# A change to a kernel

A Trainium2 kernel in raw Bass. Each change is traced through the code before it is run; then its result is given, and at the end why.

## The inputs

From the reference program:

~~~python
kernel_name = 'mk_xattn_seq_d2_seqx_r8_2ecdf2'
~~~

The reference program's inputs, by name, type and shape:

~~~text
x: float32 [64, 128, 128]
ctx_1024: float32 [64, 77, 128]
mask_Bx1xSxS2_ff0: float32 [64, 1, 128, 77]
mask_1x1xSxS2_ff0: float32 [1, 1, 128, 77]
mask_1xSxS2_bk1: bool [1, 128, 77]
L0_xattn_ln1_w: float32 [128]
L0_xattn_ln2_w: float32 [128]
L0_xattn_Wq: float32 [128, 1024]
L0_xattn_Wk: float32 [128, 256]
L0_xattn_Wv: float32 [128, 256]
L0_xattn_Wo: float32 [1024, 128]
L0_xattn_Wgate: float32 [128, 512]
L0_xattn_Wup: float32 [128, 512]
L0_xattn_Wdown: float32 [512, 128]
L1_xattn_position_encoding: float32 [1, 512, 128]
L1_xattn_content_bias: float32 [16, 64]
L1_xattn_position_bias: float32 [16, 64]
L1_xattn_segment_encoding: float32 [2, 16, 64]
L1_xattn_segment_bias: float32 [16, 64]
L1_xattn_Wq: float32 [128, 16, 64]
L1_xattn_Wk: float32 [128, 16, 64]
L1_xattn_Wv: float32 [128, 16, 64]
L1_xattn_Wr: float32 [128, 16, 64]
L1_xattn_Wo: float32 [128, 16, 64]
L1_xattn_ln1_gamma: float32 [128]
L1_xattn_ln1_beta: float32 [128]
L1_xattn_W1: float32 [128, 512]
L1_xattn_b1: float32 [512]
L1_xattn_W2: float32 [512, 128]
L1_xattn_b2: float32 [128]
L1_xattn_ln2_gamma: float32 [128]
L1_xattn_ln2_beta: float32 [128]
~~~

## The kernel

This version passes the check below. Parts that the changes do not touch are left out, as marked.

~~~python
from contextlib import ExitStack
import concourse.bass as bass
from concourse import mybir
F32 = mybir.dt.float32
U8 = mybir.dt.uint8
ALU = mybir.AluOpType
ACT = mybir.ActivationFunctionType
AX = mybir.AxisListType
B, S, C, H = 64, 128, 77, 128
NH, D = 16, 64
CC = NH // 2
GKV = 4
FF = 512
FC = FF // 128
J = S + C - 1
CW1 = C + 1
VW = D + 1
# ... lines 18 to 23 left out
def at_least(eng, sem, value):
    if isinstance(value, int) and value <= 0:
        return
    eng.wait_ge(sem, value)
def upto_last(count):
    return min(count, B) if isinstance(count, int) else count
# ... lines 30 to 35 left out
def by_pairs(eng, first, end, step):
    with eng.Fori(first // 2, end // 2) as half:
        for k in range(2):
            step(2 * half + (first % 2 + k), (first + k) % 2)
# ... lines 40 to 43 left out
def layer0(nc, d, x1T, ident, ps, halfneg):
    with ExitStack() as ctx:
# ... lines 46 to 53 left out
        wd = sb("wd", [128, FC, H])
# ... lines 55 to 57 left out
        XC = [sb(f"XC{p}", [128, 2, H]) for p in range(2)]
        XT = [sb(f"XT{p}", [128, S]) for p in range(2)]
        CT = [sb(f"CT{p}", [128, C]) for p in range(2)]
# ... lines 61 to 65 left out
        rstd = [sb(f"rstd{p}", [128, 2]) for p in range(2)]
# ... lines 67 to 70 left out
        VA = [sb(f"VA{p}", [C, GKV, VW]) for p in range(2)]
        QA = sb("QA", [128, NH, D])
        QB = sb("QB", [128, NH, D])
        QT = sb("QT", [128, CC, S])
# ... lines 75 to 81 left out
        XP = sb("XP", [128, H])
# ... lines 83 to 90 left out
        HT = sb("HT", [128, FC, S])
# ... lines 92 to 99 left out
        q_parts, q_roped, k_parts, k_roped = sem("q_parts"), sem("q_roped"), sem("k_parts"), sem("k_roped")
        qt_ready, kt_ready, qt_out, kt_out = sem("qt_ready"), sem("kt_ready"), sem("qt_out"), sem("kt_out")
        s_ready, s_masked, s_max, s_centred, p_ready = (sem(n) for n in ("s_ready", "s_masked", "s_max", "s_centred", "p_ready"))
        pt_ready, pt_out, pt_out_v = sem("pt_ready"), sem("pt_out"), sem("pt_out_v")
        pv_ready, sum_inv, a_ready = sem("pv_ready"), sem("sum_inv"), sem("a_ready")
        at_ready, at_out, wo_ready, xp_ready = sem("at_ready"), sem("at_out"), sem("wo_ready"), sem("xp_ready")
        sq2_ready, mean2_ready, rstd2_ready, hn_ready = (sem(n) for n in ("sq2_ready", "mean2_ready", "rstd2_ready", "hn_ready"))
        hnt_ready, hnt_out, gate_ready, up_ready = (sem(n) for n in ("hnt_ready", "hnt_out", "gate_ready", "up_ready"))
        tanh_ready, silu_ready, ht_ready = sem("tanh_ready"), sem("silu_ready"), sem("ht_ready")
        down_ready, x1t_out = sem("down_ready"), sem("x1t_out")
# ... lines 110 to 112 left out
        def _(sp):
            def load(b, p):
# ... lines 115 to 120 left out
                sp.dma_start(XT[p][:, :], d["xT"][b, :, :]).then_inc(x_in[p], 16)
                sp.dma_start(CT[p][:, :], d["ctxT"][:, b, :]).then_inc(x_in[p], 16)
# ... lines 123 to 133 left out
            sp.dma_start(wd[:, :, :], d["wd"]).then_inc(w_in, 16)
# ... lines 135 to 140 left out
            by_pairs(sp, 2, B, both)
        @block.tensor
        def _(pe):
            def project(f, p):
                at_least(pe, x_in[p], 40 * (f - p) + 80)
                at_least(pe, s_masked, 2 * f)
                for k in range(2):
                    mm = nc.tensor.matmul(ps[:, k, :], XT[p][:, :], wq[:, k * 512:(k + 1) * 512], start=True, stop=True)
                mm.then_inc(q_ready, 1)
            def project_kv(f, p):
                at_least(pe, xp_ready, f - 1)
# ... lines 152 to 158 stand in the diff
                for g, bank in enumerate((3, 4, 5, 7)):
                    for n in range(4 * g, 4 * g + 4):
                        mm = nc.tensor.transpose(ps[0:C, bank, (n % 4) * S:(n % 4 + 1) * S], P[:, n, :], ident[:, :])
                    mm.then_inc(pt_ready, 1)
            def transpose_normed(e):
                pe.wait_ge(hn_ready, e + 1)
                nc.tensor.transpose(ps[:, 6, 0:S], HN[:, :], ident[:, :]).then_inc(hnt_ready, 1)
            def gate_up(e):
                pe.wait_ge(hnt_out, e + 1)
                for k in range(FC):
                    mm = nc.tensor.matmul(ps[:, 6, k * S:(k + 1) * S], wgu[:, k * 128:(k + 1) * 128], HNT[:, :],
                                          start=True, stop=True)
                mm.then_inc(gate_ready, 1)
                at_least(pe, pt_out_v, upto_last(e + 2))
                for k in range(FC):
                    mm = nc.tensor.matmul(ps[:, 7, k * S:(k + 1) * S], wgu[:, FF + k * 128:FF + (k + 1) * 128], HNT[:, :],
                                          start=True, stop=True)
                mm.then_inc(up_ready, 1)
            def weigh_values(m, p):
                pe.wait_ge(pt_out, 3 * (m + 1))
                pe.wait_ge(pt_out_v, m + 1)
                for k, (a, z) in enumerate(BANKS):
                    for n in range(a, z):
                        g = n // 4
# ... lines 183 to 210 stand in the diff
                                                  KT[64 * u:64 * u + 64, k, :], start=True, stop=True)
                    mm.then_inc(s_ready, 1)
            def transpose_attn(m):
                pe.wait_ge(a_ready, 3 * (m + 1))
                for k in range(2):
                    for c in range(4 * k, 4 * k + 4):
                        mm = nc.tensor.transpose(ps[:, 3 + k, (c % 4) * S:(c % 4 + 1) * S],
                                                 A[:, c * 128:(c + 1) * 128], ident[:, :])
# ... lines 219 to 227 stand in the diff
                    mm = nc.tensor.matmul(ps[:, 2, 0:H], AT[:, c, :], wo[:, c, :], start=(c == 0), stop=(c == CC - 1))
                mm.then_inc(wo_ready, 1)
            def step(t, p, front=True, mid=True, end=True):
# ... lines 231 to 252 stand in the diff
            pe.wait_ge(w_scaled, 3)
            step(-1, 1, mid=False, end=False)
            step(0, 0, end=False)
            step(1, 1)
            step(2, 0)
            by_pairs(pe, 3, B - 1, step)
# ... lines 259 to 261 left out
        def _(act):
            def kv_evict(f, p):
# ... lines 264 to 267 left out
                nc.scalar.activation(KS[:, :], ps[0:C, 2, 0:GKV * D], ACT.Copy, scale=rstd[p][0:C, 1:2])
                nc.scalar.activation(VA[p][:, :, 0:D], ps[0:C, 2, GKV * D:].rearrange("c (g d) -> c g d", g=GKV),
                                     ACT.Copy, scale=rstd[p][0:C, 1:2]).then_inc(kv_out, 1)
            def probs_evict(m):
                for g, bank in enumerate((3, 4, 5)):
# ... lines 273 to 275 left out
                    nc.scalar.copy(PT[:, 4 * g:4 * g + 4, :], ps[0:C, bank, :].rearrange("c (n q) -> c n q", n=4)).then_inc(pt_out, 1)
            def normed_evict(e):
                act.wait_ge(hnt_ready, e + 1)
                at_least(act, up_ready, e)
                nc.scalar.copy(HNT[:, :], ps[:, 6, 0:S]).then_inc(hnt_out, 1)
            def tanh(e):
# ... lines 282 to 294 stand in the diff
                    nc.scalar.activation(P[:, 8 * k:8 * k + 8, :], P[:, 8 * k:8 * k + 8, :], ACT.Exp).then_inc(p_ready, 1)
            def attn_evict(m):
                at_least(act, wo_ready, m)
                for k in range(2):
                    act.wait_ge(at_ready, 2 * m + k + 1)
# ... lines 300 to 320 stand in the diff
            step(-1, 1, mid=False, end=False)
            step(0, 0, end=False)
            step(1, 1)
            step(2, 0)
            by_pairs(act, 3, B - 1, step)
# ... lines 326 to 328 left out
        def _(dve):
            def mean_squares(f, p):
                at_least(dve, x_in[p], 40 * (f - p) + 80)
                at_least(dve, summed, f)
                nc.vector.tensor_tensor(sq[:, :, :], XC[p][:, :, :], XC[p][:, :, :], ALU.mult).then_inc(squared, 1)
                dve.wait_ge(squared, f + 1)
                nc.vector.tensor_reduce(ss[:, :], sq[:, :, :], AX.X, ALU.add).then_inc(summed, 1)
                dve.wait_ge(summed, f + 1)
                at_least(dve, rstd_ready, f)
                nc.vector.tensor_scalar(ms[:, :], ss[:, :], 1.0 / H, EPS0, ALU.mult, ALU.add).then_inc(mean_ready, 1)
            def scaled_rope(f, p):
                dve.wait_ge(rstd_ready, f + 1)
                at_least(dve, q_parts, f)
                nc.vector.tensor_scalar(rope_s[:, :], rope_q[:, :], rstd[p][:, 0:1], None, ALU.mult).then_inc(rope_s_ready, 1)
            def rope(f):
# ... lines 344 to 350 left out
                nc.vector.tensor_tensor(QB[:, :, D // 2:], q[:, :, 0:D // 2], bcast_mid(rope_s[:, D + D // 2:], NH),
                                        ALU.mult).then_inc(q_parts, 1)
            def probs_evict(m):
                dve.wait_ge(pt_ready, 4 * (m + 1))
                at_least(dve, pv_ready, m)
                nc.vector.tensor_copy(PT[:, 12:16, :], ps[0:C, 7, :].rearrange("c (n q) -> c n q", n=4)).then_inc(pt_out_v, 1)
            def silu(e):
                dve.wait_ge(tanh_ready, e + 1)
                at_least(dve, ht_ready, e)
                nc.vector.scalar_tensor_tensor(SG[:, :], TH[:, :], 1.0, ps[:, 6, :], ALU.add, ALU.mult).then_inc(silu_ready, 1)
                dve.wait_ge(silu_ready, e + 1)
                dve.wait_ge(up_ready, e + 1)
                at_least(dve, down_ready, e)
                nc.vector.tensor_tensor(HT[:, :, :].rearrange("p k q -> p (k q)"), SG[:, :], ps[:, 7, :], ALU.mult).then_inc(ht_ready, 1)
            def normalise(m):
                dve.wait_ge(pv_ready, m + 1)
                at_least(dve, a_ready, 3 * m)
                for k, (a, z) in enumerate(BANKS):
                    o = ps[:, 3 + k, 0:(z - a) * VW].rearrange("p (n d) -> p n d", d=VW)
                    nc.vector.reciprocal(RS[:, a:z].unsqueeze(2), o[:, :, D:VW]).then_inc(sum_inv, 1)
                at_least(dve, at_ready, 2 * m)
                for k, (a, z) in enumerate(BANKS):
                    o = ps[:, 3 + k, 0:(z - a) * VW].rearrange("p (n d) -> p n d", d=VW)
                    dve.wait_ge(sum_inv, 3 * m + k + 1)
                    nc.vector.tensor_tensor(A[:, a * D:z * D].rearrange("p (n d) -> p n d", d=D), o[:, :, 0:D],
                                            bcast_last(RS[:, a:z], D), ALU.mult).then_inc(a_ready, 1)
            def mask_max(f, p):
                at_least(dve, pt_ready, 4 * f)
                at_least(dve, s_centred, 2 * f)
                for k in range(2):
                    dve.wait_ge(s_ready, 2 * f + k + 1)
# ... lines 382 to 384 left out
                    nc.vector.tensor_tensor(P[:, 8 * k:8 * k + 8, :].rearrange("p (k n) c -> p k n c", k=2), sc, mk,
                                            ALU.add).then_inc(s_masked, 1)
                for k in range(2):
                    dve.wait_ge(s_masked, 2 * f + k + 1)
                    nc.vector.tensor_reduce(MX[:, 8 * k:8 * k + 8], P[:, 8 * k:8 * k + 8, :], AX.X, ALU.max).then_inc(s_max, 1)
            def residual_norm(m, p):
# ... lines 391 to 393 left out
                nc.vector.tensor_tensor(XP[:, :], ps[:, 2, 0:H], XR[p][:, :], ALU.add).then_inc(xp_ready, 1)
                dve.wait_ge(xp_ready, m + 1)
                nc.vector.tensor_tensor(sq2[:, :], XP[:, :], XP[:, :], ALU.mult).then_inc(sq2_ready, 1)
                dve.wait_ge(sq2_ready, 2 * m + 1)
                nc.vector.tensor_reduce(ss2[:, :], sq2[:, :], AX.X, ALU.add).then_inc(sq2_ready, 1)
                dve.wait_ge(sq2_ready, 2 * m + 2)
                nc.vector.tensor_scalar(ms2[:, :], ss2[:, :], 1.0 / H, EPS0, ALU.mult, ALU.add).then_inc(mean2_ready, 1)
# ... lines 401 to 403 left out
            def step(t, p, front=True, mid=True, end=True, more=True):
                if front:
                    rope(t + 1)
                if mid:
                    probs_evict(t)
                if end:
                    silu(t - 1)
                if mid:
                    normalise(t)
                if front:
                    mask_max(t + 1, 1 - p)
                    if more:
                        mean_squares(t + 2, p)
                if mid:
                    residual_norm(t, p)
                if front and more:
                    scaled_rope(t + 2, p)
            for p in range(2):
                last = nc.vector.memset(XC[p][:, :, :], 0.0)
            last.then_inc(pads, 1)
            for p in range(2):
                last = nc.vector.memset(VA[p][:, :, :], 1.0)
# ... lines 426 to 475 left out
            def step(t, p, front=True, mid=True, more=True):
                if front:
                    rope_keys(t + 1)
                    rope_sum(t + 1)
                    centre(t + 1)
                    if more:
                        rstd_x(t + 2, p)
                if mid:
                    rstd_mlp(t)
# ... lines 485 to 494 left out
def prepare1(nc, d, t, ident, ones, ps):
    MT, GM, WT, U, DW, DC, ctxT = t["MT"], t["GM"], t["WT"], t["U"], t["DW"], t["DC"], t["ctxT"]
# ... lines 497 to 633 left out
def position_terms(nc, t, bd, x1T, ps):
    GM, WT, U = t["GM"], t["WT"], t["U"]
    with ExitStack() as ctx:
# ... lines 637 to 643 left out
        stored = [sem(f"stored{p}") for p in range(2)]
# ... lines 645 to 650 left out
        def _(act):
            def step(k, p):
                at_least(act, g_ready, 3 * (k - 1))
                nc.scalar.copy(xq[p][:, :, :], x1T[:, :, bass.ds(2 * k, 2)].rearrange("p b s -> p s b")).then_inc(xq_ready, 1)
            loop(act, step)
        @block.tensor
        def _(pe):
            def step(k, p):
                pe.wait_ge(xq_ready, k + 1)
                at_least(pe, w_added, 3 * (k - 1))
                for g, (a, z) in enumerate(BANKS):
                    nc.tensor.matmul(ps[:, 3 * p + g, 0:(z - a) * CW1], xq[p][:, :, :].rearrange("p s b -> p (s b)"),
                                     GM[:, a:z, bass.ds(S - 2 - 2 * k, CW1)], start=True, stop=True).then_inc(g_ready, 1)
            loop(pe, step)
        @block.vector
        def _(dve):
            def step(k, p):
                at_least(dve, stored[p], 16 * (k - p))
                for g, (a, z) in enumerate(BANKS):
                    dve.wait_ge(g_ready, 3 * k + g + 1)
                    nc.vector.tensor_tensor(ev[p][:, a:z, :], ps[:, 3 * p + g, 0:(z - a) * CW1].rearrange("p (n c) -> p n c", c=CW1),
                                            WT[:, a:z, bass.ds(S - 2 - 2 * k, CW1)], ALU.add).then_inc(w_added, 1)
            loop(dve, step)
        @block.gpsimd
        def _(pool):
            def step(k, p):
                pool.wait_ge(w_added, 3 * k + 3)
                nc.gpsimd.tensor_tensor(ev[p][:, :, :], ev[p][:, :, :], U[:, :, :], ALU.add).then_inc(u_added, 1)
            loop(pool, step)
        @block.sync
        def _(sp):
            def step(k, p):
                dma_after(sp, u_added, k + 1)
                for s in range(2):
                    sp.dma_start(bd[:, 2 * k + s, :], ev[p][64 * s:64 * s + 64, :, :].rearrange("b n c -> b (n c)")).then_inc(stored[p], 16)
            loop(sp, step)
            for p in range(2):
                sp.wait_ge(stored[p], 32 * (S // 4))
def layer1(nc, d, t, bd, out, x1T, ident, ps, halfneg):
    MT, DW, DC, ctxT = t["MT"], t["DW"], t["DC"], t["ctxT"]
    with ExitStack() as ctx:
# ... lines 692 to 695 left out
        wv = sb("wv", [128, NH * D])
# ... lines 697 to 700 left out
        rows = sb("rows", [128, 5, H])
# ... lines 702 to 704 left out
        XT = [sb(f"XT{p}", [128, S]) for p in range(2)]
        CT = [sb(f"CT{p}", [128, C]) for p in range(2)]
        BD = [sb(f"BD{p}", [128, NH, CW1]) for p in range(2)]
        DS = sb("DS", [128, NH])
        T = sb("T", [128, NH, C])
        Z = sb("Z", [128, NH, 2, C])
        X1 = [sb(f"X1{p}", [128, H]) for p in range(2)]
        VA = [sb(f"VA{p}", [C, NH, VW]) for p in range(2)]
        P = sb("P", [128, NH, C])
        MX = sb("MX", [128, NH])
        PT = sb("PT", [C, NH, S])
        RS = sb("RS", [128, NH])
        A = sb("A", [128, NH * D])
        AT = sb("AT", [128, CC, S])
        Y = sb("Y", [128, 2, H])
        st = sb("st", [128, 2, 6])
        mv = sb("mv", [128, 2, 2])
        ve = sb("ve", [128, 2])
        rs = sb("rs", [128, 2])
        NRM = sb("NRM", [128, 2, H])
        Z1 = sb("Z1", [128, H])
        ZB = sb("ZB", [128, H])
        ZT = sb("ZT", [128, S])
        HT = sb("HT", [128, FC, S])
        OUT = [sb(f"OUT{p}", [128, H]) for p in range(2)]
        w_in, pads = sem("w_in"), sem("pads")
        bd_in = [sem(f"bd_in{p}") for p in range(2)]
# ... lines 732 to 739 stand in the diff
        @block.sync
        def _(sp):
            def load(b, p):
# ... lines 743 to 749 left out
            for tile, n in ((wv, "wv1"), (w1, "w1"), (b1, "b1"), (seg8, "seg"), (nm, "cmask")):
# ... lines 751 to 753 left out
            sp.dma_start(rows[:, :, :], d["rows"].partition_broadcast(128)).then_inc(w_in, 16)
            def step(b, p):
                load(b, p)
                store(b - 2, p)
            def store(b, p):
                dma_after(sp, e["out_ready"], b + 1)
                sp.dma_start(out[b, :, :], OUT[p][:, :]).then_inc(stored[p], 16)
            by_pairs(sp, 2, B, step)
            store(B - 2, 0)
            store(B - 1, 1)
            for p in range(2):
# ... lines 765 to 775 stand in the diff
                for k in range(3):
                    if part == 1:
                        pe.wait_ge(e["z_out"], 3 * f + k + 1)
# ... lines 779 to 782 left out
                                              ctxT[:, bass.ds(f, 2), :].rearrange("p b c -> p (b c)"), start=True, stop=True)
                    mm.then_inc(e["z_ready"], 1)
            def transpose_probs(m):
# ... lines 786 to 792 stand in the diff
                        mm = nc.tensor.transpose(ps[0:C, bank, (n % 4) * S:(n % 4 + 1) * S], P[:, n, :], ident[:, :])
                    mm.then_inc(e["pt_ready"], 1)
            def transpose_normed(b):
                pe.wait_ge(e["z1_ready"], b + 1)
                nc.tensor.transpose(ps[:, 6, 0:S], Z1[:, :], ident[:, :]).then_inc(e["zt_ready"], 1)
            def up(b):
                pe.wait_ge(e["zt_out"], b + 1)
                for k in range(FC):
                    mm = nc.tensor.matmul(ps[:, 6, k * S:(k + 1) * S], w1[:, k * 128:(k + 1) * 128], ZT[:, :], start=True, stop=True)
                mm.then_inc(e["h_ready"], 1)
            def weigh_values(m, p):
                pe.wait_ge(e["pt_out"], 3 * (m + 1))
                pe.wait_ge(e["pt_out_v"], m + 1)
                for k, (a, z) in enumerate(BANKS):
                    for n in range(a, z):
                        mm = nc.tensor.matmul(ps[:, 3 + k, (n - a) * VW:(n - a + 1) * VW], PT[:, n, :], VA[p][:, n, :],
# ... lines 809 to 821 stand in the diff
                    pe.wait_ge(e["z_out"], 3 * f + 6)
                else:
                    pe.wait_ge(e["s_added"], 3 * f)
                for k, (a, z) in enumerate(BANKS):
                    nc.tensor.matmul(ps[:, k, 0:(z - a) * C], XT[p][:, :], Z[:, a:z, p, :],
                                     start=True, stop=True).then_inc(e["s_ready"], 1)
            def transpose_attn(m):
                pe.wait_ge(e["a_ready"], 3 * (m + 1))
                for k in range(2):
                    for c in range(4 * k, 4 * k + 4):
                        mm = nc.tensor.transpose(ps[:, 3 + k, (c % 4) * S:(c % 4 + 1) * S], A[:, c * 128:(c + 1) * 128], ident[:, :])
                    mm.then_inc(e["at_ready"], 1)
            def down(b):
                pe.wait_ge(e["ht_out"], b + 1)
                for k in range(FC):
                    mm = nc.tensor.matmul(ps[:, 5, 0:H], HT[:, k, :], w2[:, k, :], start=(k == 0), stop=(k == FC - 1))
# ... lines 838 to 850 stand in the diff
                    transpose_probs(t)
                if front and p == 1:
                    fold_context(t + 1, 1)
                if end:
                    transpose_normed(t - 1)
                    up(t - 1)
# ... lines 857 to 864 stand in the diff
                    down(t - 1)
# ... lines 866 to 882 stand in the diff
                if part == 0:
                    at_least(act, e["s_ready"], 3 * f)
                for k in range(3 * part, 3 * part + 3):
                    a, z = Z_HEADS[k]
                    act.wait_ge(e["z_ready"], 3 * f + k + 1)
                    nc.scalar.copy(Z[:, a:z, :, :].rearrange("p n b c -> p (n b c)"), ps[:, k % 3, 0:(z - a) * 2 * C]) \
                        .then_inc(e["z_out"], 1)
            def probs_evict(m):
                for g, bank in enumerate((3, 4, 5)):
# ... lines 892 to 894 left out
                    nc.scalar.copy(PT[:, 4 * g:4 * g + 4, :], ps[0:C, bank, :].rearrange("c (n q) -> c n q", n=4)).then_inc(e["pt_out"], 1)
            def normed_evict(b):
                act.wait_ge(e["zt_ready"], b + 1)
                at_least(act, e["h_ready"], b)
                nc.scalar.copy(ZT[:, :], ps[:, 6, 0:S]).then_inc(e["zt_out"], 1)
            def relu(b):
                act.wait_ge(e["h_ready"], b + 1)
                at_least(act, e["down_ready"], b)
                for k in range(FC):
                    last = nc.scalar.activation(HT[:, k, :], ps[:, 6, k * S:(k + 1) * S], ACT.Relu, bias=b1[:, k:k + 1])
                last.then_inc(e["ht_out"], 1)
            def values_evict(f, p):
# ... lines 907 to 913 stand in the diff
                    nc.scalar.activation(P[:, a:z, :], P[:, a:z, :], ACT.Exp).then_inc(e["p_ready"], 1)
            def attn_evict(m):
                at_least(act, e["wo_ready"], m)
                for k in range(2):
# ... lines 918 to 925 stand in the diff
                    fold_evict(t + 1, 1)
# ... lines 927 to 939 stand in the diff
            fetch(0, 0)
            step(-1, 1, mid=False, end=False)
            step(0, 0, end=False)
            step(1, 1)
            step(2, 0)
            by_pairs(act, 3, B - 3, step)
            step(B - 3, 1)
            step(B - 2, 0, more=False)
            step(B - 1, 1, front=False)
# ... lines 949 to 960 stand in the diff
                nc.vector.tensor_copy(PT[:, 12:16, :], ps[0:C, 7, :].rearrange("c (n q) -> c n q", n=4)).then_inc(e["pt_out_v"], 1)
            def normalise(m):
                dve.wait_ge(e["pv_ready"], m + 1)
                at_least(dve, e["a_ready"], 3 * m)
                for k, (a, z) in enumerate(BANKS):
                    o = ps[:, 3 + k, 0:(z - a) * VW].rearrange("p (n d) -> p n d", d=VW)
                    nc.vector.reciprocal(RS[:, a:z].unsqueeze(2), o[:, :, D:VW]).then_inc(e["sum_inv"], 1)
                at_least(dve, e["at_ready"], 2 * m)
                for k, (a, z) in enumerate(BANKS):
                    o = ps[:, 3 + k, 0:(z - a) * VW].rearrange("p (n d) -> p n d", d=VW)
                    dve.wait_ge(e["sum_inv"], 3 * m + k + 1)
                    nc.vector.tensor_tensor(A[:, a * D:z * D].rearrange("p (n d) -> p n d", d=D), o[:, :, 0:D],
                                            bcast_last(RS[:, a:z], D), ALU.mult).then_inc(e["a_ready"], 1)
            def add_max(f):
# ... lines 975 to 977 left out
                for k, (a, z) in enumerate(BANKS):
                    dve.wait_ge(e["s_ready"], 3 * f + k + 1)
                    nc.vector.tensor_tensor(P[:, a:z, :], ps[:, k, 0:(z - a) * C].rearrange("p (n c) -> p n c", c=C),
                                            T[:, a:z, :], ALU.add).then_inc(e["s_added"], 1)
                for k, (a, z) in enumerate(BANKS):
                    dve.wait_ge(e["s_added"], 3 * f + k + 1)
                    nc.vector.tensor_reduce(MX[:, a:z], P[:, a:z, :], AX.X, ALU.max).then_inc(e["s_max"], 1)
# ... lines 985 to 991 stand in the diff
                nc.vector.bn_stats(st[:, k, :], Y[:, k, :]).then_inc(stat, 1)
                dve.wait_ge(stat, 2 * b + 1)
                dve.nop(nofuse=True)
# ... lines 995 to 1037 stand in the diff
        def _(pool):
            def terms(f, p):
                pool.wait_ge(e["ds_ready"], f + 1)
                at_least(pool, e["s_added"], 3 * f)
                nc.gpsimd.tensor_tensor(T[:, :, :], bcast_mid(seg[:, :], NH), bcast_last(DS[:, :], C), ALU.mult).then_inc(e["t_seg"], 1)
                pool.wait_ge(e["t_seg"], f + 1)
                nc.gpsimd.tensor_tensor(T[:, :, :], T[:, :, :], bcast_mid(nm[:, :], NH), ALU.add).then_inc(e["t_mask"], 1)
# ... lines 1045 to 1085 stand in the diff
            return ctx.enter_context(nc.sbuf_tensor(name, shape, dt))
        ps = ctx.enter_context(nc.psum_tensor("ps", [128, 8, BANK], F32))
        bd = nc.dram_tensor("bd_scratch", [B, S, NH * CW1], F32, kind="Internal").ap()
        ident = sb("ident", [128, 128])
        ones = sb("ones", [128, 128])
        halfneg = sb("halfneg", [128, 2])
        x1T = sb("x1T", [128, B, S])
        c_in = ctx.enter_context(nc.semaphore("c_in"))
        with nc.Block() as block:
            @block.sync
            def _(sp):
                sp.dma_start(ident[:, :], d["ident"]).then_inc(c_in, 16)
# ... lines 1098 to 1104 left out
        with nc.sbuf_tensor("GM", [128, NH, J], F32) as GM, nc.sbuf_tensor("WT", [128, NH, J], F32) as WT, \
                nc.sbuf_tensor("U", [128, NH, CW1], F32) as U:
# ... lines 1107 to 1162 left out
~~~

## The check

Each version is built for the chip and then run in the instruction-level simulator with its race detector on. The run must end, and the outputs must be finite and agree with the reference within bounds. A version can fail by a data race, a semaphore race, a deadlock, NaN or inf, wrong values, a read of memory that it has not written, or a refusal by the build. The simulator fills memory that was never written with NaN and refuses most reads of bytes that still belong to an earlier tile. The race detector takes semaphore waits and drains, with what follows from them, as order. Queue order serves between TensorE's matmuls and transposes, except in the row-tile case below; on another engine it does not order a compute instruction's write after an earlier compute instruction's read, whatever the distance. It also counts as data races, when nothing orders them, two engines on one PSUM bank and 32-partition quadrant, reads included; two matmuls from different row tiles of one tiling mode into one bank and quadrant; and two Pool instructions in which different Q7 cores both read or both write the same 16 partitions, the cores being counted from each operand's start partition. A wait on an engine's compute instruction covers its earlier compute instructions. Most reads of SBUF or PSUM bytes last written under another tensor's name are refused, padding included.

## Change 1, to the kernel above

~~~diff
--- before.py
+++ after.py
@@ -152,7 +152,6 @@
                 nc.tensor.matmul(ps[0:C, 2, :], CT[p][:, :], wkv[:, :], start=True, stop=True).then_inc(kv_ready, 1)
             def transpose_probs(m):
                 at_least(pe, at_out, 2 * m)
-                at_least(pe, x1t_out, m - 1)
                 at_least(pe, a_ready, 3 * m)
                 at_least(pe, s_masked, 2 * (m + 1))
                 pe.wait_ge(p_ready, 2 * (m + 1))
@@ -183,28 +182,31 @@
                         mm = nc.tensor.matmul(ps[:, 3 + k, (n - a) * VW:(n - a + 1) * VW], PT[:, n, :], VA[p][:, g, :],
                                               start=True, stop=True)
                 mm.then_inc(pv_ready, 1)
-            def transpose_qk(f):
-                at_least(pe, silu_ready, f - 1)
-                at_least(pe, ht_ready, f - 1)
-                if isinstance(f, int) and f < 2:
-                    at_least(pe, pt_out_v, f)
-                    at_least(pe, xp_ready, f - 1)
-                pe.wait_ge(q_roped, f + 1)
-                for k in range(2):
-                    for c in range(4 * k, 4 * k + 4):
-                        mm = nc.tensor.transpose(ps[:, 6 + k, (c % 4) * S:(c % 4 + 1) * S],
-                                                 QA[:, 2 * c:2 * c + 2, :].rearrange("q u d -> q (u d)"), ident[:, :])
-                    mm.then_inc(qt_ready, 1)
+            def transpose_k(f):
                 pe.wait_ge(kv_out, f + 1)
                 pe.wait_ge(k_roped, f + 1)
                 for a in range(2):
                     mm = nc.tensor.transpose(ps[:, 2, a * C:(a + 1) * C], KA[:, a * 128:(a + 1) * 128], ident[0:C, 0:C])
                 mm.then_inc(kt_ready, 1)
+            def transpose_q(f, k):
+                if k == 0:
+                    at_least(pe, silu_ready, f - 1)
+                    if isinstance(f, int) and f < 2:
+                        at_least(pe, s_masked, 2 * f)
+                        at_least(pe, pt_out_v, f)
+                    pe.wait_ge(q_roped, f + 1)
+                else:
+                    at_least(pe, ht_ready, f - 1)
+                for c in range(4 * k, 4 * k + 4):
+                    mm = nc.tensor.transpose(ps[:, 6 + k, (c % 4) * S:(c % 4 + 1) * S],
+                                             QA[:, 2 * c:2 * c + 2, :].rearrange("q u d -> q (u d)"), ident[:, :])
+                mm.then_inc(qt_ready, 1)
             def scores(f):
-                pe.wait_ge(qt_out, 2 * (f + 1))
                 pe.wait_ge(kt_out, f + 1)
                 pe.wait_ge(q_parts, f + 1)
+                at_least(pe, x1t_out, f - 1)
                 for k in range(2):
+                    pe.wait_ge(qt_out, 2 * f + k + 1)
                     for i in range(4):
                         for u in range(2):
                             mm = nc.tensor.matmul(ps[:, S_BANKS[2 * k + u], i * C:(i + 1) * C], QT[64 * u:64 * u + 64, 4 * k + i, :],
@@ -219,9 +221,11 @@
                     mm.then_inc(at_ready, 1)
             def down(e):
                 pe.wait_ge(ht_ready, e + 1)
+                at_least(pe, q_parts, upto_last(e + 3))
+                at_least(pe, s_masked, 2 * upto_last(e + 2))
                 for k in range(FC):
-                    nc.tensor.matmul(ps[:, 5, 0:S], wd[:, k, :], HT[:, k, :], start=(k == 0), stop=False)
-                nc.tensor.matmul(ps[:, 5, 0:S], XP[:, :], ident[:, :], start=False, stop=True).then_inc(down_ready, 1)
+                    nc.tensor.matmul(ps[:, 0, 0:S], wd[:, k, :], HT[:, k, :], start=(k == 0), stop=False)
+                nc.tensor.matmul(ps[:, 0, 0:S], XP[:, :], ident[:, :], start=False, stop=True).then_inc(down_ready, 1)
             def project_out(m):
                 pe.wait_ge(at_out, 2 * (m + 1))
                 for c in range(CC):
@@ -231,22 +235,24 @@
                 if front:
                     project(t + 1, 1 - p)
                     project_kv(t + 1, 1 - p)
+                if end:
+                    transpose_normed(t - 1)
                 if mid:
                     transpose_probs(t)
                 if end:
-                    transpose_normed(t - 1)
                     gate_up(t - 1)
                 if mid:
                     weigh_values(t, p)
                 if front:
-                    transpose_qk(t + 1)
+                    transpose_k(t + 1)
+                    transpose_q(t + 1, 0)
+                if end:
+                    down(t - 1)
+                if front:
+                    transpose_q(t + 1, 1)
                     scores(t + 1)
                 if mid:
                     transpose_attn(t)
-                if end:
-                    if mid:
-                        pe.wait_ge(a_ready, 3 * (t + 1))
-                    down(t - 1)
                 if mid:
                     project_out(t)
             pe.wait_ge(w_in, 16 * NW)
@@ -282,13 +288,13 @@
                 act.wait_ge(gate_ready, e + 1)
                 at_least(act, silu_ready, e)
                 nc.scalar.activation(TH[:, :], ps[:, 6, :], ACT.Tanh, scale=0.5).then_inc(tanh_ready, 1)
-            def qk_evict(f):
+            def k_evict(f):
                 at_least(act, s_ready, 2 * f)
-                for k in range(2):
-                    act.wait_ge(qt_ready, 2 * f + k + 1)
-                    nc.scalar.copy(QT[:, 4 * k:4 * k + 4, :], ps[:, 6 + k, :].rearrange("c (n q) -> c n q", n=4)).then_inc(qt_out, 1)
                 act.wait_ge(kt_ready, f + 1)
                 nc.scalar.copy(KT[:, :, :], ps[:, 2, 0:2 * C].rearrange("p (a c) -> p a c", a=2)).then_inc(kt_out, 1)
+            def q_evict(f, k):
+                act.wait_ge(qt_ready, 2 * f + k + 1)
+                nc.scalar.copy(QT[:, 4 * k:4 * k + 4, :], ps[:, 6 + k, :].rearrange("c (n q) -> c n q", n=4)).then_inc(qt_out, 1)
             def exps(f):
                 for k in range(2):
                     act.wait_ge(s_centred, 2 * f + k + 1)
@@ -300,21 +306,25 @@
                     nc.scalar.copy(AT[:, 4 * k:4 * k + 4, :], ps[:, 3 + k, :].rearrange("c (n q) -> c n q", n=4)).then_inc(at_out, 1)
             def x1_evict(e):
                 act.wait_ge(down_ready, e + 1)
-                nc.scalar.copy(x1T[:, e, :], ps[:, 5, 0:S]).then_inc(x1t_out, 1)
+                nc.scalar.copy(x1T[:, e, :], ps[:, 0, 0:S]).then_inc(x1t_out, 1)
             def step(t, p, front=True, mid=True, end=True):
                 if front:
                     kv_evict(t + 1, 1 - p)
+                if end:
+                    normed_evict(t - 1)
                 if mid:
                     probs_evict(t)
                 if end:
-                    normed_evict(t - 1)
                     tanh(t - 1)
                 if front:
-                    qk_evict(t + 1)
-                if mid:
-                    attn_evict(t)
+                    k_evict(t + 1)
+                    q_evict(t + 1, 0)
                 if end:
                     x1_evict(t - 1)
+                if front:
+                    q_evict(t + 1, 1)
+                if mid:
+                    attn_evict(t)
                 if front:
                     exps(t + 1)
             act.wait_ge(pads, 2)
@@ -732,8 +742,8 @@
         stored = [sem(f"stored{p}") for p in range(2)]
         names = ("seg_ready xt_ready dd_ready ds_ready t_seg t_mask t_ready z_ready z_out v_ready v_out s_ready s_added s_max "
                  "s_centred p_ready pt_ready pt_out pt_out_v pv_ready sum_inv a_ready at_ready at_out wo_ready "
-                 "y_ready stat1 var1 rstd1 nrm1 gam1 z1_ready zb_ready zt_ready zt_out h_ready ht_out down_ready "
-                 "w_ready stat2 var2 rstd2 nrm2 gam2 out_ready").split()
+                 "y_ready stat1 var1 rstd1 nrm1 z1_ready zb_ready zt_ready zt_out h_ready ht_out down_ready "
+                 "w_ready stat2 var2 rstd2 nrm2 out_ready").split()
         e = {n: sem(n) for n in names}
         NW = 8
         block = ctx.enter_context(nc.Block())
@@ -765,11 +775,15 @@
                 sp.wait_ge(stored[p], 16 * (B // 2))
         @block.tensor
         def _(pe):
-            def front1(f, p):
-                pe.wait_ge(e["xt_ready"], f + 1)
-                at_least(pe, e["v_out"], 2 * f)
-                nc.tensor.matmul(ps[:, 7, 0:NH], XT[p][:, :], DW[:, :], start=True, stop=True)
-                nc.tensor.transpose(ps[:, 7, 128:256], XT[p][:, :], ident[:, :]).then_inc(e["dd_ready"], 1)
+            def rows_and_segments(f, p, rows_of=True, more=True):
+                if rows_of:
+                    at_least(pe, e["pt_out_v"], f)
+                    at_least(pe, e["v_out"], 2 * f + 2)
+                    mm = nc.tensor.transpose(ps[:, 7, 128:256], XT[p][:, :], ident[:, :])
+                if more:
+                    pe.wait_ge(e["xt_ready"], f + 2)
+                    mm = nc.tensor.matmul(ps[:, 7, 0:NH], XT[1 - p][:, :], DW[:, :], start=True, stop=True)
+                mm.then_inc(e["dd_ready"], 1)
             def fold_context(f, part):
                 if part == 0:
                     at_least(pe, e["s_added"], 3 * f)
@@ -786,7 +800,7 @@
                 at_least(pe, e["at_out"], 2 * m)
                 at_least(pe, e["a_ready"], 3 * m)
                 at_least(pe, e["w_ready"], m - 1)
-                pe.wait_ge(e["ds_ready"], upto_last(m + 2))
+                pe.wait_ge(e["v_out"], 2 * upto_last(m + 2))
                 pe.wait_ge(e["p_ready"], 3 * (m + 1))
                 for g, bank in enumerate((3, 4, 5, 7)):
                     for n in range(4 * g, 4 * g + 4):
@@ -809,13 +823,11 @@
                                               start=True, stop=True)
                 mm.then_inc(e["pv_ready"], 1)
             def values(f, p):
-                at_least(pe, e["ht_out"], f - 1)
-                at_least(pe, e["pt_out_v"], f)
-                if isinstance(f, int):
-                    pe.wait_ge(e["ds_ready"], f + 1)
-                    at_least(pe, e["y_ready"], f - 1)
-                for k in range(2):
-                    nc.tensor.matmul(ps[0:C, 6 + k, :], CT[p][:, :], wv[:, k * 512:(k + 1) * 512], start=True, stop=True) \
+                at_least(pe, e["w_ready"], f - 2)
+                at_least(pe, e["a_ready"], 3 * (f - 1))
+                pe.wait_ge(e["ds_ready"], f + 1)
+                for k, bank in enumerate((5, 7)):
+                    nc.tensor.matmul(ps[0:C, bank, :], CT[p][:, :], wv[:, k * 512:(k + 1) * 512], start=True, stop=True) \
                         .then_inc(e["v_ready"], 1)
             def scores(f, p):
                 if p == 0:
@@ -838,13 +850,12 @@
                 mm.then_inc(e["down_ready"], 1)
             def project_out(m, p):
                 pe.wait_ge(e["at_out"], 2 * (m + 1))
-                pe.wait_ge(e["v_out"], 2 * upto_last(m + 2))
                 for c in range(CC):
                     mm = nc.tensor.matmul(ps[:, 6, 0:H], AT[:, c, :], wo[:, c, :], start=(c == 0), stop=(c == CC - 1))
                 mm.then_inc(e["wo_ready"], 1)
-            def step(t, p, front=True, mid=True, end=True):
-                if front:
-                    front1(t + 1, 1 - p)
+            def step(t, p, front=True, mid=True, end=True, more=True):
+                if front:
+                    values(t + 1, 1 - p)
                     if p == 1:
                         fold_context(t + 1, 0)
                 if mid:
@@ -857,8 +868,8 @@
                 if mid:
                     weigh_values(t, p)
                 if front:
-                    values(t + 1, 1 - p)
                     scores(t + 1, 1 - p)
+                    rows_and_segments(t + 1, 1 - p, more=more)
                 if mid:
                     transpose_attn(t)
                 if end:
@@ -866,17 +877,21 @@
                 if mid:
                     project_out(t, p)
             pe.wait_ge(w_in, 16 * NW)
+            rows_and_segments(-1, 1, rows_of=False)
             step(-1, 1, mid=False, end=False)
             step(0, 0, end=False)
             step(1, 1)
             step(2, 0)
-            by_pairs(pe, 3, B - 1, step)
+            by_pairs(pe, 3, B - 3, step)
+            step(B - 3, 1)
+            step(B - 2, 0, more=False)
             step(B - 1, 1, front=False)
             step(B, 0, front=False, mid=False)
         @block.scalar
         def _(act):
             def fetch(f, p):
-                at_least(act, e["s_ready"], 3 * (f - 1))
+                if not isinstance(f, int) or f >= 2:
+                    act.wait_ge(e["dd_ready"], f)
                 nc.scalar.copy(XT[p][:, :], x1T[:, f, :])
                 nc.scalar.copy(CT[p][:, :], ctxT[:, f, :]).then_inc(e["xt_ready"], 1)
             def fold_evict(f, part):
@@ -907,7 +922,7 @@
                 at_least(act, e["pv_ready"], f - 1)
                 for k in range(2):
                     act.wait_ge(e["v_ready"], 2 * f + k + 1)
-                    nc.scalar.copy(VA[p][:, 8 * k:8 * k + 8, 0:D], ps[0:C, 6 + k, :].rearrange("c (n d) -> c n d", d=D)).then_inc(e["v_out"], 1)
+                    nc.scalar.copy(VA[p][:, 8 * k:8 * k + 8, 0:D], ps[0:C, 5 + 2 * k, :].rearrange("c (n d) -> c n d", d=D)).then_inc(e["v_out"], 1)
             def exps(f):
                 for k, (a, z) in enumerate(BANKS):
                     act.wait_ge(e["s_centred"], 3 * f + k + 1)
@@ -918,8 +933,12 @@
                     act.wait_ge(e["at_ready"], 2 * m + k + 1)
                     nc.scalar.copy(AT[:, 4 * k:4 * k + 4, :], ps[:, 3 + k, :].rearrange("c (n q) -> c n q", n=4)).then_inc(e["at_out"], 1)
             def step(t, p, front=True, mid=True, end=True, more=True):
-                if front and p == 1:
-                    fold_evict(t + 1, 0)
+                if front and more:
+                    fetch(t + 2, p)
+                if front:
+                    values_evict(t + 1, 1 - p)
+                    if p == 1:
+                        fold_evict(t + 1, 0)
                 if mid:
                     probs_evict(t)
                 if front and p == 1:
@@ -927,13 +946,9 @@
                 if end:
                     normed_evict(t - 1)
                     relu(t - 1)
-                if front:
-                    values_evict(t + 1, 1 - p)
                 if mid:
                     attn_evict(t)
                 if front:
-                    if more:
-                        fetch(t + 2, p)
                     exps(t + 1)
             act.wait_ge(pads, 1)
             act.wait_ge(w_in, 16 * NW)
@@ -949,12 +964,15 @@
             step(B, 0, front=False, mid=False)
         @block.vector
         def _(dve):
-            def segment_diff(f, p):
-                dve.wait_ge(e["dd_ready"], f + 1)
-                at_least(dve, e["t_seg"], f)
-                nc.vector.tensor_tensor(DS[:, :], ps[:, 7, 0:NH], DC[:, :], ALU.add)
-                at_least(dve, e["y_ready"], f - 1)
-                nc.vector.tensor_copy(X1[p][:, :], ps[:, 7, 128:256]).then_inc(e["ds_ready"], 1)
+            def rows_and_segments(f, p, rows_of=True, more=True):
+                dve.wait_ge(e["dd_ready"], f + 2)
+                if more:
+                    at_least(dve, e["t_seg"], f + 1)
+                    last = nc.vector.tensor_tensor(DS[:, :], ps[:, 7, 0:NH], DC[:, :], ALU.add)
+                if rows_of:
+                    at_least(dve, e["y_ready"], f - 1)
+                    last = nc.vector.tensor_copy(X1[p][:, :], ps[:, 7, 128:256])
+                last.then_inc(e["ds_ready"], 1)
             def probs_evict(m):
                 dve.wait_ge(e["pt_ready"], 4 * (m + 1))
                 at_least(dve, e["pv_ready"], m)
@@ -985,7 +1003,7 @@
                     dve.wait_ge(e["s_max"], 3 * f + k + 1)
                     nc.vector.tensor_tensor(P[:, a:z, :], P[:, a:z, :], bcast_last(MX[:, a:z], C), ALU.subtract) \
                         .then_inc(e["s_centred"], 1)
-            def layer_norm(k, b, source_ready):
+            def layer_norm(k, b, source_ready, outp, done, scale_row, shift_row):
                 stat, var, rstd, nrm = (e[n + str(k + 1)] for n in ("stat", "var", "rstd", "nrm"))
                 dve.wait_ge(source_ready, b + 1)
                 at_least(dve, stat, 2 * b)
@@ -995,43 +1013,49 @@
                 nc.vector.bn_aggr(mv[:, k, :], st[:, k, :]).then_inc(stat, 1)
                 dve.wait_ge(stat, 2 * b + 2)
                 nc.vector.tensor_scalar(ve[:, k:k + 1], mv[:, k, 1:2], EPS1, None, ALU.add).then_inc(var, 1)
+                nc.vector.scalar_tensor_tensor(NRM[:, k, :], Y[:, k, :], mv[:, k, 0:1], rows[:, scale_row, :],
+                                               ALU.subtract, ALU.mult).then_inc(nrm, 1)
+                dve.wait_ge(nrm, b + 1)
                 dve.wait_ge(rstd, b + 1)
-                at_least(dve, e["gam" + str(k + 1)], b)
-                nc.vector.tensor_scalar(NRM[:, k, :], Y[:, k, :], mv[:, k, 0:1], rs[:, k:k + 1], ALU.subtract, ALU.mult).then_inc(nrm, 1)
+                nc.vector.scalar_tensor_tensor(outp, NRM[:, k, :], rs[:, k:k + 1], rows[:, shift_row, :],
+                                               ALU.mult, ALU.add).then_inc(done, 1)
             def norm1(m, p):
                 dve.wait_ge(e["wo_ready"], m + 1)
-                at_least(dve, e["nrm1"], m)
                 nc.vector.tensor_tensor(Y[:, 0, :], ps[:, 6, 0:H], X1[p][:, :], ALU.add).then_inc(e["y_ready"], 1)
-                layer_norm(0, m, e["y_ready"])
-            def norm2(b):
+                at_least(dve, e["zt_ready"], m)
+                at_least(dve, e["zb_ready"], m)
+                layer_norm(0, m, e["y_ready"], Z1[:, :], e["z1_ready"], 0, 1)
+            def norm2(b, p):
                 dve.wait_ge(e["down_ready"], b + 1)
                 dve.wait_ge(e["zb_ready"], b + 1)
-                at_least(dve, e["nrm2"], b)
                 nc.vector.tensor_tensor(Y[:, 1, :], ps[:, 5, 0:H], ZB[:, :], ALU.add).then_inc(e["w_ready"], 1)
-                layer_norm(1, b, e["w_ready"])
-            def step(t, p, front=True, mid=True, end=True):
-                if front:
-                    segment_diff(t + 1, 1 - p)
+                at_least(dve, stored[p], 8 * (b - p))
+                layer_norm(1, b, e["w_ready"], OUT[p][:, :], e["out_ready"], 3, 4)
+            def step(t, p, front=True, mid=True, end=True, more=True):
                 if mid:
                     probs_evict(t)
                     normalise(t)
                 if front:
                     add_max(t + 1)
+                    rows_and_segments(t + 1, 1 - p, more=more)
+                if mid:
+                    norm1(t, p)
                 if end:
-                    norm2(t - 1)
-                if mid:
-                    norm1(t, p)
+                    norm2(t - 1, 1 - p)
             for p in range(2):
                 last = nc.vector.memset(VA[p][:, :, :], 1.0)
             last.then_inc(pads, 1)
             dve.wait_ge(w_in, 16 * NW)
             nc.vector.tensor_copy(seg[:, :], seg8[:, :])
             nc.vector.tensor_scalar(nm[:, :], nm[:, :], -1e30, None, ALU.mult).then_inc(e["seg_ready"], 1)
+            rows_and_segments(-1, 1, rows_of=False)
             step(-1, 1, mid=False, end=False)
             step(0, 0, end=False)
             step(1, 1)
             step(2, 0)
-            by_pairs(dve, 3, B - 1, step)
+            by_pairs(dve, 3, B - 3, step)
+            step(B - 3, 1)
+            step(B - 2, 0, more=False)
             step(B - 1, 1, front=False)
             step(B, 0, front=False, mid=False)
         @block.gpsimd
@@ -1045,41 +1069,34 @@
                 pool.wait_ge(e["t_mask"], f + 1)
                 at_least(pool, bd_in[p], 16 * (f - p) + 32)
                 nc.gpsimd.tensor_tensor(T[:, :, :], T[:, :, :], BD[p][:, :, 0:C], ALU.add).then_inc(e["t_ready"], 1)
-            def weigh_norm(k, b, scale_row, shift_row, outp, done):
-                var, rstd, nrm, gam = (e[n + str(k + 1)] for n in ("var", "rstd", "nrm", "gam"))
-                pool.wait_ge(var, b + 1)
-                at_least(pool, nrm, b)
-                nc.gpsimd.tensor_tensor(rs[:, k:k + 1], ve[:, k:k + 1], halfneg[:, 0:1], ALU.pow).then_inc(rstd, 1)
-                pool.wait_ge(nrm, b + 1)
-                nc.gpsimd.tensor_tensor(NRM[:, k, :], NRM[:, k, :], rows[:, scale_row, :], ALU.mult).then_inc(gam, 1)
-                pool.wait_ge(gam, b + 1)
-                nc.gpsimd.tensor_tensor(outp, NRM[:, k, :], rows[:, shift_row, :], ALU.add).then_inc(done, 1)
-            def norm1(m):
-                at_least(pool, e["zt_ready"], m)
-                at_least(pool, e["zb_ready"], m)
-                weigh_norm(0, m, 0, 1, Z1[:, :], e["z1_ready"])
+            def rstd(k, b):
+                pool.wait_ge(e[f"var{k + 1}"], b + 1)
+                nc.gpsimd.tensor_tensor(rs[:, k:k + 1], ve[:, k:k + 1], halfneg[:, 0:1], ALU.pow).then_inc(e[f"rstd{k + 1}"], 1)
+            def residual_bias(m):
                 pool.wait_ge(e["z1_ready"], m + 1)
                 at_least(pool, e["w_ready"], m)
                 nc.gpsimd.tensor_tensor(ZB[:, :], Z1[:, :], rows[:, 2, :], ALU.add).then_inc(e["zb_ready"], 1)
-            def norm2(b, p):
-                at_least(pool, stored[p], 8 * (b - p))
-                weigh_norm(1, b, 3, 4, OUT[p][:, :], e["out_ready"])
-            def step(t, p, front=True, mid=True, end=True):
-                if front:
-                    terms(t + 1, 1 - p)
+            def step(t, p, mid=True, end=True, more=True):
+                if mid:
+                    rstd(0, t)
                 if end:
-                    norm2(t - 1, 1 - p)
-                if mid:
-                    norm1(t)
+                    rstd(1, t - 1)
+                if mid:
+                    residual_bias(t)
+                if more:
+                    terms(t + 2, p)
             pool.wait_ge(w_in, 16 * NW)
             pool.wait_ge(e["seg_ready"], 1)
+            terms(0, 0)
             step(-1, 1, mid=False, end=False)
             step(0, 0, end=False)
             step(1, 1)
             step(2, 0)
-            by_pairs(pool, 3, B - 1, step)
-            step(B - 1, 1, front=False)
-            step(B, 0, front=False, mid=False)
+            by_pairs(pool, 3, B - 3, step)
+            step(B - 3, 1)
+            step(B - 2, 0, more=False)
+            step(B - 1, 1, more=False)
+            step(B, 0, mid=False, more=False)
 def build(nc, d, out):
     with ExitStack() as ctx:
         def sb(name, shape, dt=F32):
~~~

### Trace

**Step 1, inventory.**
- Layer 0, PE: `transpose_probs` loses `x1t_out`. `transpose_qk` splits into `transpose_k` (bank 2) and `transpose_q` (banks 6, 7). `scores` gains `x1t_out` and waits on `qt_out` per half. `down` moves from bank 5 to bank 0, with `q_parts` and `s_masked` waits. The step order changes.
- Layer 0, ACT: matching evictions and a new order.
- Layer 1, PE: `front1` becomes `rows_and_segments` (bank 7, one batch ahead for the segments). `values` moves to banks 5 and 7. `transpose_probs` waits on `v_out`, and `project_out` loses a wait.
- Layer 1, ACT: `fetch` waits on `dd_ready`, and `values_evict` moves to the front of the step.
- Layer 1, DVE: both layer norms finish here. Pool keeps `rstd`, `residual_bias` and `terms(t + 2)`. The `gam` semaphores go.

**Step 2, bank 0 in layer 0.** Does `down(t-1)` overwrite projected q while DVE reads it? It waits `q_parts >= upto_last(t+2)`, which `rope(t+1)` raises last. For t=1 the value is 3, for t=62 it is 64, and for t=63 it is capped at 64. Scores of batch t were read under `s_masked >= 2(t+1)`. The next writer is `scores(t+1)`, which waits `x1t_out >= t`, so `x1_evict(t-1)` has ended. At t=64, `down(63)` needs `x1_evict(62)`. It waits `ht_ready` 64, whose silu waited `tanh_ready` 64, an ACT instruction later than that eviction. Ordered.

**Step 3, earlier `transpose_normed`.** It now writes bank 6 ahead of the `s_masked` wait in `transpose_probs(t)`. With `front`, `project(t+1)` has already waited `s_masked >= 2(t+1)`. At t=63 there is no project. `hn_ready` 63 depends on `residual_norm(62)`, which DVE issues after `mask_max(63)`, and a wait on a later DVE instruction covers that read. At t=64, `down(62)` has already waited `ht_ready` 63, so bank 6 is free there too.

**Step 4, banks 6, 7 and 2.** `transpose_q(t+1,0)` waits `silu_ready >= t`, the last reader of bank 6. Its second half waits `ht_ready >= t`, the last reader of bank 7. For f=1, `s_masked` 2 and `pt_out_v` 1 are waited. For larger f, `gate_up` has waited `pt_out_v`. The dropped `xp_ready` stands in `project_kv`. `k_evict` waits `s_ready` 2f before KT is rewritten, and `q_evict` follows it on ACT, so QT is protected. The definition of `S_BANKS` is left out. A first half that used bank 7 would matter, but nothing printed shows that.

**Step 5, layer 0 cycle.** PE needs `ht_ready` t before `transpose_q(t+1,1)`. DVE runs `silu(t-1)` before `normalise(t)` and `mask_max(t+1)`, needing `gate_up`, ACT's tanh and the earlier `down(t-2)`. ACT's order (normed, probs, tanh, k, q0, x1, q1, attn) mirrors PE's. The chain moves forward.

**Step 6, counts in layer 1.** The call with f=-1 brings `dd_ready` and `ds_ready` to 1, so call f leaves f+2, and DVE waits `dd_ready` f+2. `values(f)` waits `ds_ready` f+1, which is call f-1. `terms(f)` waits f+1, the call that made DS for f. DS is next overwritten in call f after `t_seg >= f+1`, which is `terms(f)`. The last call is f=63 with `more=False`, giving 65 on both sides with a transpose only. These agree.

**Step 7, XT and CT reuse.** `fetch(f)` overwrites the slot of f-2 after `dd_ready >= f`, which is call f-2, issued after `scores(f-2)` and `values(f-2)`. PE call t+1 waits `xt_ready` t+3, supplied by `fetch(t+2)` at the head of ACT step t. That fetch needs only PE step t-1. At startup `fetch(0)` and `fetch(1)` need no wait. The final fetch is 63, at t=61.

**Step 8, bank 5.** `values(t+1)` waits `w_ready >= t-1` (norm2(t-2) has read `down(t-2)`) and `a_ready >= 3t` (normalise(t-1)). `transpose_probs(t)` then waits `v_out` 2(t+2). `down(t-1)` follows `transpose_attn(t)` with its `a_ready` 3(t+1). Every pair has a wait.

**Step 9, bank 7 at the tail.** At t=63, does `transpose_probs` race with DVE's X1 copy, now that its `ds_ready` wait is gone and `values` is skipped? It waits `w_ready >= 62`, raised by norm2(61) in DVE step 62. DVE issues that after `rows_and_segments(63)`, so the wait covers the copy. For t<=62, `values(t+1)` waits `ds_ready` t+2 directly. `rows_and_segments(t+1)` itself waits `pt_out_v` and `v_out`.

**Step 10, bank 6.** Values no longer use it. `project_out(t)` follows `down(t-1)`, which waited `ht_out`. `transpose_normed(t)` waits `z1_ready`, later on DVE than the Y read. The removed `v_out` wait has no bank left to guard.

**Step 11, norms on DVE.** NRM is read and then rewritten on one queue, which the check does not order. The `stat` waits in between name DVE instructions issued after the old read, so they cover it. Y and mv: their old reader raised `nrm`, and `dve.wait_ge(nrm, b + 1)` ran last trip. ve: DVE waited `rstd`. rs: Pool's `var` wait covers the earlier reader. Z1 waits `zt_ready` and `zb_ready`. OUT waits `stored[p]` 8(b-p), for b=63 496=16·31. X1's same-engine read at m=63 is covered by the `stat` waits of step 62.

**Step 12, arithmetic and operands.** (Y-mean)·scale, then ·rstd+shift, equals the former order of factors. Rows 0/1 and 3/4 are kept, and DVE waited `w_in`. The operands are SBUF tensors starting at partition 0, with [128,1] scalars: legal, no quadrant mismatch.

**Step 13, Pool and SP cycle.** `terms(t+2)` sits at the end of Pool step t and may need the load of t+2. SP reaches that load after `store(t-1)`, which needs norm2(t-1). That norm's `rstd(1,t-1)` precedes `terms(t+2)` in the same Pool step. DVE step t needs only `terms(t+1)`. The waits inside `load` are left out. Pool's last `terms` is 63 at t=61, and its last `rstd(1)` is 63 at t=64. No cycle appears.

**Step 14, weighing.** No printed line yields a fault. The riskiest access is the bank 7 write of the last `transpose_probs`, closed by `at_least(pe, e["w_ready"], m - 1)`. The remaining doubt lies in `S_BANKS` and the unseen load waits. The forecast is a pass.

Verdict before the run: it passes the check (chance of passing: 86 in 100).

### Result

The version failed with a data race.

~~~text
PsumBankConflict: PSUM bank conflict (core 0): PE WRITE(ps) and the earlier DVE READ(ps) both use PSUM bank 5, partitions 0-31, and nothing orders them: the earlier instruction is DVE instruction #3795 and engine PE is only synchronized with DVE instructions through #3794.
Prior Instruction I-4669 : DVE TensorTensor wait:S[l1_zb_ready]>=63 out=[dt.float32@l1_Y_set+128:[[256, 128], [1, 128]]] in=[dt.float32@ps_set+2560:[[4096, 128], [1, 128]], dt.float32@l1_ZB_set:[[128, 128], [1, 128]]] op=AluOpType.add  update:S[l1_w_ready]++1
Current Instruction I-3626 :  PE Matmult wait:S[l1_ht_out]>=64 out=[dt.float32@ps_set+2560:[[4096, 128], [1, 128]]] in=[dt.float32@l1_w2_set:[[512, 128], [1, 128]], dt.float32@l1_HT_set:[[512, 128], [1, 128]]] start_tensor_calc=True stop_tensor_calc=False tile_size=(128, 128) tile_position=(0, 0) 
~~~

## Trying a fix

The message sets the first matmul of layer 1's `down(63)` (`l1_ht_out` 64, bank 5) against the DVE add of `norm2(62)` (`l1_zb_ready` 63), which reads `down(62)` there. Up to t=63, `transpose_attn(t)` waits for `a_ready` 3(t+1), from `normalise(t)`, which DVE issues after `norm2(t-2)`. At t=64 there is no `mid`: PE's newest DVE wait is `z1_ready` 64, from `norm1(63)`. The change issues `norm1(t)` before `norm2(t-1)`, so DVE #3795 comes just after what that wait covers; the old order put it before. `down(b)` itself must wait for `w_ready` b, the count that add raises. Undoing the DVE order, and Pool's with it, would also order it, but would undo part of the change. The other printed tail writes have their own waits.

~~~diff
--- before.py
+++ after.py
@@ -846,4 +846,5 @@
             def down(b):
                 pe.wait_ge(e["ht_out"], b + 1)
+                at_least(pe, e["w_ready"], b)
                 for k in range(FC):
                     mm = nc.tensor.matmul(ps[:, 5, 0:H], HT[:, k, :], w2[:, k, :], start=(k == 0), stop=(k == FC - 1))
~~~

For `down(63)` the new wait asks for `w_ready` 63, which is exactly the increment on the add named in the message. For b=0 it adds nothing, and in the loop it names `norm2(t-2)`, which DVE issues in step t-1, before anything that depends on `down(t-1)`, so no cycle arises. The failure stands at the last PE step, so little is left for it to hide beyond the last norm and store, whose counts agree. Chance of passing: 93 in 100.

The patched version passed the check.

The run confirms that one wait on `w_ready` in `down(b)` ends the conflict and that no second fault stood behind it in the check; the patched version was not run on a chip. It cures the fault. In middle trips `a_ready` already implies the wait, so it adds no order there; at t=64 PE stays behind the bank 5 read. A wait before the last `step` call on PE would also serve.

## Why change 1 failed

The deciding rule is the check's: two engines on one PSUM bank and 32-partition quadrant need order from waits or drains, and a wait on an engine's compute instruction covers its earlier compute instructions, not its next. Before the change, DVE's `norm2(t - 1)` came first, and Pool's Z1 write followed `nrm` of `norm1`, so `z1_ready` reached PE only after the bank 5 read.

The Trainium skill's PSUM page makes overlapping accesses by two engines to one bank and quadrant a hardware error. Whether a chip would overlap them is unclear (not run): DVE's read follows Z1 at once, while PE still goes through two ACT stages.

The trace in hindsight. Step 8 went wrong. It says "`down(t-1)` follows `transpose_attn(t)` with its `a_ready` 3(t+1)" and ends "Every pair has a wait". That holds only while `mid` is true. The last trip, `step(B, 0, front=False, mid=False)`, was not run by hand for bank 5, although step 9 did treat a tail for bank 7, and its `w_ready` 62 holds.

Step 11 checked the SBUF buffers of the reordered norms but not what the swap took away from `z1_ready` as cover for `norm2`. Step 10's `down(t-1)`, "which waited `ht_out`", serves bank 6 and says nothing of bank 5. Step 14 therefore ranked the wrong access as riskiest, and its "No printed line yields a fault" is false: every line that decides this race is printed.

To carry over. When a change swaps two blocks on one engine or moves a signalling write to another engine, recheck which earlier accesses that semaphore still covers, and do it separately for the drain trip, where the calls carrying the other waits are switched off.
